# A change to a kernel

A Trainium2 kernel in raw Bass. Each change is traced through the code before it is run; then its result is given, and at the end why.

## The inputs

From the reference program:

~~~python
kernel_name = 'mk_adaln_d1_jaxref_r8_d6f58e'
~~~

The reference program's inputs, by name, type and shape:

~~~text
L0_attn_x: float32 [4, 512, 128]
L0_attn_w_qkv: float32 [384, 128]
L0_attn_b_qkv: float32 [384]
L0_attn_w_out: float32 [128, 128]
L0_attn_b_out: float32 [128]
L0_attn_q_gamma: float32 [16, 8]
L0_attn_k_gamma: float32 [16, 8]
L0_ffn_w_gate: float32 [352, 128]
L0_ffn_w_up: float32 [352, 128]
L0_ffn_w_down: float32 [128, 352]
L0_c: float32 [4, 128]
L0_wmod: float32 [128, 768]
~~~

## The kernel

This version passes the check below. Parts that the changes do not touch are left out, as marked.

~~~python
from contextlib import ExitStack
import numpy as np
import concourse.bass as bass
from concourse import mybir
F32 = mybir.dt.float32
BF16 = mybir.dt.bfloat16
I32 = mybir.dt.int32
ALU = mybir.AluOpType
ACT = mybir.ActivationFunctionType
AX = mybir.AxisListType
P = 128
QB = 16
LN_EPS = 1e-5
# ... lines 14 to 20 left out
LN1_STATS, LN1_RSTD, LN1_APPLY, X_TURN, X_MODULATE = 0, 1, 2, 3, 4
PROJECT = (5, 13)
# ... lines 23 to 33 stand in the diff
W_SCALE, W_ROUND, W_TURN, W_COPY = (25, 27, 29), (26, 28, 30), (8, 10, 12), (9, 11, 13)
def rope_tables(length, heads, dim):
    half = dim // 2
    inv = (1.0 / ROPE_THETA ** (np.arange(half, dtype=np.float32) / half)).astype(np.float32)
# ... lines 38 to 43 left out
def adaln_block(nc, x_in, w_qkv, b_qkv, w_out, b_out, q_gamma, k_gamma, w_gate, w_up, w_down, c_in, w_mod, out):
    B, L, C = x_in.shape
    H, D = q_gamma.shape
    I = w_gate.shape[0]
    T = L // P
    G = H // 4
    U = G * T
    NI = (I + P - 1) // P
    IH = I // 2
    IL = I - (NI - 1) * P
    NX, NH = C // QB, I // QB
    SLOTS = 6
    K_ROWS = 96
    STACK_LOADS = 2 * 3
    MAX_ROW = SLOTS * D
    CONSTS = 7
    SCALE = 1.0 / float(np.sqrt(np.float32(D)))
    assert C == P and H * D == P and L == 512 and I % (2 * QB) == 0
    ctx = ExitStack()
    with ctx:
        def sb(name, shape, dt=F32):
            return ctx.enter_context(nc.sbuf_tensor(name, shape, dt))
        def psum(name, shape, dt=F32):
            return ctx.enter_context(nc.psum_tensor(name, shape, dt))
        def sem(name):
            return ctx.enter_context(nc.semaphore(name))
# ... lines 70 to 80 left out
        parts_dram = nc.dram_tensor("parts_scratch", (2, 3, D, H, L), BF16, kind="Internal").ap()
        x_sb = sb("x_sb", [P, B, T, C])
# ... lines 83 to 102 left out
        modb = sb("modb", [P, B, 4, C])
# ... lines 104 to 109 left out
        mv = sb("mv", [P, 2, T, 2])
        lnv = sb("lnv", [P, 2, T])
        rstd = sb("rstd", [P, 2, T])
# ... lines 113 to 121 left out
        q_stack = sb("q_stack", [K_ROWS, 2, H, L], BF16)
        k_stack = sb("k_stack", [K_ROWS, 2, H, L], BF16)
        v_sb = sb("v_sb", [P, 2, T * H, 32])
        probs = sb("probs", [P, 4, 2, L])
        oT = sb("oT", [P, L])
        den = sb("den", [P, T * 4])
        o_tok = sb("o_tok", [P, T, C])
        xr = sb("xr", [P, 2, T, C])
        attn_out = sb("attn_out", [P, T, C])
        o_cT = attn_out[:, :, :].rearrange("p t c -> p (t c)")
        x2 = sb("x2", [P, 2, T, C])
        mod_t1, mod_t2 = x2[:, 0], x2[:, 1]
        WQ = T * C
        n2 = sb("n2", [P, T, C])
        h2 = n2[:, :, :].rearrange("p t c -> p (t c)")
        amax = sb("amax", [P, WQ // QB])
# ... lines 138 to 143 left out
        xq = h2
        xqT = sb("xqT", [P, L])
# ... lines 146 to 153 left out
        hq = sb("hq", [P, NI * P])
        hqT = sb("hqT", [P, NI, P])
        ffn_out = sb("ffn_out", [P, C])
        sc = psum("scores", [P, 2, 2, L])
        ps_o = psum("ps_o", [P, L])
        ps_p = psum("ps_p", [P, L])
        ps_t = psum("ps_t", [P, L])
# ... lines 161 to 177 left out
        s_ln2_stats, s_ln2_rstd = sem("ln2_stats_ready"), sem("ln2_rstd_ready")
# ... lines 179 to 182 left out
        s_t_full, s_t_free = sem("tail_bank_full"), sem("tail_bank_free")
# ... lines 184 to 193 left out
        s_pv = sem("pv_done")
        s_ot = sem("o_copied")
        s_xr = sem("residual_base_ready")
        s_x2 = sem("x2_ready")
        s_h2 = sem("h2_ready")
        s_qa = sem("quant_scaled")
        s_qb = sem("quant_rounded")
        s_sig_e, s_sig_c, s_sig = sem("sigmoid_exp_done"), sem("sigmoid_capped"), sem("sigmoid_done")
        s_hid = sem("hidden_ready")
        s_mx_full, s_mx_free = sem("max_scores_full"), sem("max_scores_free")
        s_mx_step = sem("max_split_step")
        s_mx_turned, s_mx_parts, s_mx_stored = sem("max_turned"), sem("max_parts_ready"), sem("max_rows_stored")
        s_y = sem("y_ready")
        s_out = [sem(f"output_stored_{i}") for i in range(2)]
        P0, T0, F0 = 2, B, 3
        XT_USE, Q_USE, QSS_USE, K_USE, KSS_USE, V_USE = range(6)
        FIRST_ORDER = (XT_USE, Q_USE, K_USE, V_USE, QSS_USE, KSS_USE)
        def parts_done(p, s, i=2):
            return 3 * (2 * p + s) + i + 1
# ... lines 213 to 216 left out
        def p_bank(p, i):
            if p == 0 and i in (K_USE, KSS_USE):
                return ps_o
            return ps_f if p == 0 and i == V_USE else ps_p
        def project_at(p, s):
# ... lines 222 to 266 stand in the diff
            return 3 + q_order[key]
        block = ctx.enter_context(nc.Block())
        @block.sync
        def _(sp):
            sp.dma_start(x_sb[:, 0], x_in[0].rearrange("(t p) c -> p t c", p=P)).then_inc(s_x[0], 16)
            sp.dma_start(ident[:, :], ident_dram).then_inc(s_w, 16)
            sp.dma_start(w_rows[:, 0:3, :], w_qkv.rearrange("(i p) c -> p i c", p=C)).then_inc(s_w, 16)
            sp.dma_start(w_rows[:, 3, :], w_out).then_inc(s_w, 16)
            sp.dma_start(cT[:, :], c_in.rearrange("b c -> c b"), allow_slow_non_contiguous=True).then_inc(s_small, 16)
            sp.dma_start(wmod, w_mod).then_inc(s_small, 16)
# ... lines 277 to 300 left out
            def store_parts(p, s):
# ... lines 302 to 312 left out
                src = parts_dram[s].rearrange("a d h n -> a d (h n)")
                for first, count, q_part in ((0, 3, 0), (3, 2, 1), (5, 1, 2)):
                    rows = stack[first * D:(first + count) * D, par].rearrange("r h n -> r (h n)")
                    if s:
                        sp.dma_start(rows, src[0:count].rearrange("a d m -> (a d) m")).then_inc(s_stack[par], 16)
                    else:
                        same = src[q_part].unsqueeze(0).broadcast_to([count, D, H * L])
                        sp.dma_start(rows, same).then_inc(s_stack[par], 16)
            def max_rows(b):
                sp.wait_ge(s_mx_parts, b + 1)
                for i in range(3):
                    row = q_stack[MAX_ROW + i:MAX_ROW + i + 1, b % 2].rearrange("o h (t n) -> o (h t) n", t=T)
                    sp.dma_start(row, max_parts[:, i, :]).then_inc(s_mx_stored, 16)
            def store_out(f, t):
                sp.wait_ge(s_y, T * f + t + 1)
                sp.dma_start(out[f, t * P:(t + 1) * P, :], x2[:, f % 2, t, :]).then_inc(s_out[f % 2], 16)
            for b in range(-1, B + 2):
                if b == 0:
                    sp.wait_ge(s_flag, 1)
                    unsafe = sp.value_load(flag[0:1, 0:1], min_val=0, max_val=1)
                if 0 <= b < B:
                    with sp.If(unsafe > 0):
                        max_rows(b)
                for tick in range(2 * U):
                    for s in range(2):
                        if b + 1 < B and tick == project_at(b + 1, s) + PARTS:
# ... lines 339 to 348 stand in the diff
        def _(pe):
            def bank(full, free, use):
                if use:
                    pe.wait_ge(free, use)
# ... lines 353 to 366 left out
            def ffn_weights(i):
                pe.wait_ge(s_qb, i + 1)
                bank(s_f_full, s_f_free, i)
                for n in range(NI):
                    at = (i * NI + n) * P
# ... lines 372 to 394 left out
            def values(p):
                if p:
                    pe.wait_ge(s_rms_read, 2 * p + 2)
                for t in range(T):
                    ins = pe.matmul(p_bank(p, V_USE)[:, t * P:(t + 1) * P], hT[:, t * P:(t + 1) * P], w_T[:, 2, :],
# ... lines 400 to 414 stand in the diff
                if b:
                    pe.wait_ge(s_exp, 2 * U * b)
                for h in range(H):
                    if H * b + h:
                        pe.wait_ge(s_mx_free, H * b + h)
                    for t in range(T):
                        ins = pe.matmul(sc[:, t // 2, t % 2, :], q_stack[0:MAX_ROW, b % 2, h, t * P:(t + 1) * P],
                                        k_stack[0:MAX_ROW, b % 2, h, :], start=True, stop=True)
                    ins.then_inc(s_mx_full, 1)
                pe.wait_ge(s_mx_free, H * (b + 1))
# ... lines 425 to 465 stand in the diff
                psum_bank, _, free, _, need = ffn_bank(f, key, t)
                if need:
# ... lines 468 to 475 stand in the diff
            def hq_turn(f, t):
                pe.wait_ge(s_qb, quant(f, t) + 1)
                out_bank = ffn_use(f, "h", t)
                for n in range(NI):
                    ins = pe.transpose(out_bank[:, n * P:(n + 1) * P], hq[:, n * P:(n + 1) * P], ident[:, :])
                ins.then_inc(s_f_full, 1)
            def down(f, t):
                pe.wait_ge(s_f_free, ffn_bank(f, "h", t)[3] + 1)
                out_bank = ffn_use(f, "d", t)
                for n in range(NI):
                    ins = pe.matmul(out_bank[:, 0:C], hqT[:, n, :], wd_T[:, n, :], start=(n == 0), stop=(n == NI - 1))
                ins.then_inc(s_f_full, 1)
            for b in range(-1, B + 2):
# ... lines 489 to 496 left out
                for tick in range(2 * U):
                    u, second = divmod(tick, 2)
                    if 0 <= b < B:
                        if not second and u + 1 < U:
                            scores(b, u + 1, 0)
# ... lines 502 to 510 stand in the diff
                        for s in range(2):
                            if tick == project_at(b + 1, s):
# ... lines 513 to 516 left out
                            values(b + 1)
                    if b == 0 and tick in MOD_ROWS:
# ... lines 519 to 541 stand in the diff
            def link(ins):
                nonlocal steps
                steps += 1
                ins.then_inc(s_act, 1)
                act.wait_ge(s_act, steps)
            act.preload_act_table_set("natural_log_exp_and_others")
            act.wait_ge(s_small, 32)
            act.activation(sil_e[:, :], cT[:, :], ACT.Exp, scale=-1.0).then_inc(s_sil_e, 1)
# ... lines 550 to 560 stand in the diff
                               scale=1.0 / D).then_inc(s_rms_read, 1)
                act.wait_ge(s_rms_read, 2 * p + s + 1)
                act.activation(rms_inv[:, s, :], rms_inv[:, s, :], ACT.Exp, scale=-0.5).then_inc(s_rms, 1)
            def softmax_exp(b, u, j):
                n = 2 * (U * b + u) + j
                act.wait_ge(s_sc, n + 1)
                if n >= 4:
                    act.wait_ge(s_pv, n // 2 - 1)
                act.activation(probs[:, n % 4], sc[:, j], ACT.Exp).then_inc(s_exp, 1)
            def copy_gate_up(f, t, half):
                psum_bank, full, free, n, _ = ffn_bank(f, f"g{half}", t)
                act.wait_ge(full, n + 1)
                if T * f + t >= 2 and half == 0:
                    act.wait_ge(s_hid, T * f + t - 1)
                act.activation(gu[:, t % 2, :, half * IH:(half + 1) * IH],
                               psum_bank[:, 0:2 * IH].rearrange("p (a n) -> p a n", a=2), ACT.Copy).then_inc(free, 1)
                if half:
                    act.wait_ge(free, n + 1)
                    act.activation(sig[:, t % 2], gu[:, t % 2, 0, :], ACT.Exp, scale=-1.0).then_inc(s_sig_e, 1)
            def sigmoid(f, t):
                act.wait_ge(s_sig_c, T * f + t + 1)
                link(act.activation(sig[:, t % 2], sig[:, t % 2], ACT.Ln, bias=1.0))
                act.activation(sig[:, t % 2], sig[:, t % 2], ACT.Exp, scale=-1.0).then_inc(s_sig, 1)
            for b in range(-1, B + 2):
                for n in range(2) if 0 <= b < B else ():
                    softmax_exp(b, 0, n)
                for tick in range(2 * U):
                    if 0 <= b < B and tick + 2 < 2 * U:
                        softmax_exp(b, tick // 2 + 1, tick % 2)
                    if b + 1 < B:
                        if tick == LN1_RSTD:
                            norm_rstd(0, b + 1)
                        for s in range(2):
                            if tick == project_at(b + 1, s) + RMS:
# ... lines 595 to 609 stand in the diff
            def link(ins):
                nonlocal steps
                steps += 1
                ins.then_inc(s_dve, 1)
                dve.wait_ge(s_dve, steps)
            dve.memset(q_stack[:, 0].rearrange("p h n -> p (h n)").bitcast(F32), 0.0).then_inc(s_q0, 1)
# ... lines 616 to 630 left out
            dve.tensor_copy(w_T[:, :, :].rearrange("p i c -> p (i c)"), ps_p[:, :]).then_inc(s_w_T, 1)
            dve.wait_ge(s_p_full, 2)
            dve.tensor_copy(shift_a[:, :], ps_p[:, 0:B])
            dve.tensor_scalar(scale_a[:, :], ps_p[:, B:2 * B], 1.0, None, ALU.add).then_inc(s_mod_a, 1)
            dve.wait_ge(s_mod_a, 1)
            def score_bound():
                dve.wait_ge(s_const, 16 * CONSTS)
                link(dve.tensor_tensor(gam_rows[0:1, 0, :], gam_rows[0:1, 0, :], gam_rows[0:1, 1, :], ALU.mult))
                link(dve.tensor_reduce(bound[0:1, 0:1], gam_rows[0:1, 0, :], AX.X, ALU.max, apply_absolute_value=True))
# ... lines 640 to 650 stand in the diff
                dve.wait_ge(s_ln1_rstd, p + 1)
                for t in range(T):
                    ins = dve.tensor_scalar(xn[:, t, :], x_sb[:, p, t, :], mv[:, 0, t, 0:1], rstd[:, 0, t:t + 1],
                                            ALU.subtract, ALU.mult)
                ins.then_inc(s_xn, 1)
            def x_modulate(p):
                dve.wait_ge(s_p_full, p_use(p, XT_USE) + 1)
                dve.tensor_scalar(hT[:, :], ps_p[:, :], scale_a[:, p:p + 1], shift_a[:, p:p + 1],
                                  ALU.mult, ALU.add).then_inc(s_hT, 1)
# ... lines 660 to 672 left out
            def normalise(p, s):
# ... lines 674 to 684 left out
                ins = dve.tensor_tensor(rest[:, :], normed, parts[:, s, 0, :], ALU.subtract)
# ... lines 686 to 693 left out
            def values(p):
# ... lines 695 to 701 left out
                for t in range(T):
                    ins = dve.tensor_tensor(v_sb[:, p % 2, t * H:(t + 1) * H, 0:D],
# ... lines 704 to 720 left out
            def quant_scale(src, blocks, count):
                slot = count % 2
                if count >= 2:
                    dve.wait_ge(s_qb, count - 1)
                n = blocks * QB
                s3 = src.rearrange("p (b k) -> p b k", k=QB)
                wide = lambda a: a.unsqueeze(2).broadcast_to([P, blocks, QB])
                link(dve.tensor_reduce(amax[:, 0:blocks], s3, AX.X, ALU.max, apply_absolute_value=True))
                dve.tensor_scalar(bscale[:, slot, 0:blocks], amax[:, 0:blocks], 1.0 / 6.0, 1e-12, ALU.mult, ALU.max)
                link(dve.tensor_scalar(bshrunk[:, 0:blocks], amax[:, 0:blocks], TIE_DOWN / 6.0, 1e-12 * TIE_DOWN,
                                       ALU.mult, ALU.max))
                link(dve.reciprocal(brecip[:, 0:blocks], bshrunk[:, 0:blocks]))
                link(dve.tensor_tensor(qn[:, slot, 0:n].rearrange("p (b k) -> p b k", k=QB), s3,
                                       wide(brecip[:, 0:blocks]), ALU.mult))
                link(dve.tensor_scalar(qm[:, slot, 0:n].bitcast(I32), qn[:, slot, 0:n].bitcast(I32), EXP_MASK, None,
                                       ALU.bitwise_and))
                dve.tensor_scalar(qm[:, slot, 0:n], qm[:, slot, 0:n], 1.0, HALF_STEP, ALU.max, ALU.mult).then_inc(s_qa, 1)
# ... lines 738 to 748 left out
            def row_maxima(b):
# ... lines 750 to 756 left out
                dve.tensor_copy(max_turned[:, :], sc[0:H * T, 0, 0, 0:P]).then_inc(s_mx_step, 1)
# ... lines 758 to 763 left out
                dve.tensor_copy(max_parts[:, 1, :], max_rest[:, :]).then_inc(s_mx_step, 1)
# ... lines 765 to 804 stand in the diff
            def hidden(f, t):
                dve.wait_ge(s_sig, T * f + t + 1)
                link(dve.tensor_tensor(hid[:, :], gu[:, t % 2, 0, :], sig[:, t % 2], ALU.mult))
                dve.tensor_tensor(hid[:, :], gu[:, t % 2, 1, :], hid[:, :], ALU.mult).then_inc(s_hid, 1)
                dve.wait_ge(s_hid, T * f + t + 1)
                quant_scale(hid[:, :], NH, quant(f, t))
            def copy_hq(f, t):
                psum_bank, full, free, n, _ = ffn_bank(f, "h", t)
                dve.wait_ge(full, n + 1)
                dve.tensor_copy(hqT[:, :, :].rearrange("p n c -> p (n c)"), psum_bank[:, 0:NI * P]).then_inc(free, 1)
            def gate_out(f, t):
                psum_bank, full, free, n, _ = ffn_bank(f, "d", t)
                dve.wait_ge(full, n + 1)
                if T * f + t:
                    dve.wait_ge(s_y, T * f + t)
                dve.tensor_tensor(ffn_out[:, :], psum_bank[:, 0:C], modb[:, f, 3, :], ALU.mult).then_inc(free, 1)
            for b in range(-1, B + 2):
# ... lines 822 to 824 left out
                if 0 <= b < B:
# ... lines 826 to 851 stand in the diff
                            x_modulate(p)
# ... lines 853 to 863 left out
                    if b == 0 and tick in W_SCALE:
# ... lines 865 to 891 stand in the diff
            def link(ins):
                nonlocal steps
                steps += 1
                ins.then_inc(s_pool, 1)
                pool.wait_ge(s_pool, steps)
# ... lines 897 to 916 left out
            def square(p, s):
# ... lines 918 to 920 left out
                pool.tensor_tensor(rot_sq[:, s, :], rot[:, s, :], rot[:, s, :], ALU.mult).then_inc(s_sq, 1)
# ... lines 922 to 926 left out
            def residual_base(p):
                if p == 0:
                    pool.wait_ge(s_mod, 1)
# ... lines 930 to 940 stand in the diff
                    pool.wait_ge(s_qb, count)
                pool.wait_ge(s_qa, count + 1)
                link(pool.tensor_tensor(qr[:, 0:n], qn[:, slot, 0:n], qm[:, slot, 0:n], ALU.add))
                link(pool.tensor_tensor(qr[:, 0:n], qr[:, 0:n], qm[:, slot, 0:n], ALU.subtract))
                pool.tensor_tensor(dst.rearrange("p (b k) -> p b k", k=QB), qr[:, 0:n].rearrange("p (b k) -> p b k", k=QB),
                                   bscale[:, slot, 0:blocks].unsqueeze(2).broadcast_to([P, blocks, QB]),
                                   ALU.mult).then_inc(s_qb, 1)
            def add_residual(f, t):
                _, _, free, n, _ = ffn_bank(f, "d", t)
                pool.wait_ge(free, n + 1)
# ... lines 951 to 969 stand in the diff
                                square(b + 1, s)
# ... lines 971 to 999 left out
~~~

## The check

Each version is built for the chip and then run in the instruction-level simulator with its race detector on. The run must end, and the outputs must be finite and agree with the reference within bounds. A version can fail by a data race, a semaphore race, a deadlock, NaN or inf, wrong values, a read of memory that it has not written, or a refusal by the build. The simulator fills memory that was never written with NaN and refuses most reads of bytes that still belong to an earlier tile.

## Change 1, to the kernel above

~~~diff
--- before.py
+++ after.py
@@ -23,11 +23,12 @@
 FIRST_PROJECT = (5, 6)
 TERMS, SQUARE, SUM_SQUARES, RMS, NORMALISE, SPLIT, PARTS = 1, 2, 5, 6, 7, 9, 10
 VALUES, FIRST_VALUES, BOUND = 21, 7, 9
-TAIL_COPY, TAIL_TURN, TAIL_DIVIDE = 0, 1, 2
-CHANNELS_TURN, CHANNELS_COPY, PROJECT_OUT, GATE_A, RESIDUAL = 3, 4, 5, 6, 7
-LN2_STATS, LN2_RSTD, LN2_APPLY = 8, 9, 10
-XQ_SCALE, XQ_ROUND, XQ_TURN, XQ_COPY = 13, 15, 19, 20
-TILE_FIRST, TILE_PITCH, LATE_PITCH = 21, 8, 4
+COPY, TURN, DIVIDE, C_TURN, C_COPY, PROJECT_OUT, GATE_A, RESIDUAL = range(8)
+LN2_STATS, LN2_RSTD, LN2_APPLY, XQ_SCALE, XQ_ROUND, XQ_TURN, XQ_COPY, FIRST, PITCH = range(8, 17)
+WHOLE = (0, 1, 2, 3, 4, 5, 6, 7, 8, 9, 10, 13, 15, 20, 20, 22, 8)
+BEFORE_LAST = (0, 1, 2, 3, 4, 5, 6, 7, 8, 9, 10, 13, 15, 19, 20, 21, 4)
+HALF_1 = (0, 1, 2, 3, 4, 5, 6, 7, 8, 9, 10, 11, 12, 15, 16, 17, 4)
+HALF_2 = (0, 1, 2, 3, 4, 5, 6, 7, 8, 9, 10, 11, 12, 15, 16, 17, 4)
 GATE_UP, GU_COPY, CAP, SIGMOID, HIDDEN, ROUND = (0, 2), (1, 3), 4, 5, 6, 8
 H_TURN, H_COPY, DOWN, GATE_B, ADD, STORE = 12, 13, 14, 15, 16, 17
 MOD_ROWS, CLEAR_SECOND, MOD_FINISH, BASE_0 = (1, 3, 5, 7), 8, 11, 16
@@ -222,45 +223,57 @@
             return (PROJECT if p else FIRST_PROJECT)[s]
         def values_at(p):
             return VALUES if p else FIRST_VALUES
-        def tile_at(f, t):
-            return TILE_FIRST + (TILE_PITCH if f < B - 2 else LATE_PITCH) * t
-        def following(b, tick):
-            return [(f, 2 * U * (b - 1 - f) + tick) for f in (b - 2, b - 1) if 0 <= f < B]
+        jobs = [(b, 0, T) for b in range(B - 1)] + [(B - 1, 0, T // 2), (B - 1, T // 2, T // 2)]
+        J = len(jobs)
+        stages = [WHOLE] * (B - 2) + [BEFORE_LAST, HALF_1, HALF_2]
+        def units_done(j, g):
+            b, t0, nt = jobs[j]
+            return U * b + G * t0 + nt * (g + 1)
+        def groups_due(b, tick, stage):
+            return [(j, g) for j in range(J) for g in range(G)
+                    if 2 * U * b + tick - 2 * units_done(j, g) == stages[j][stage]]
+        def jobs_due(b, tick, stage):
+            return [j for j in range(J) if 2 * U * b + tick - 2 * units_done(j, G - 1) == stages[j][stage]]
+        def tiles_due(b, tick, after):
+            return [(f, t0 + i) for j, (f, t0, nt) in enumerate(jobs) for i in range(nt)
+                    if 2 * U * b + tick - 2 * units_done(j, G - 1) == stages[j][FIRST] + stages[j][PITCH] * i + after]
         t_order, f_order, g_order, q_order = {}, {}, {}, {}
         for b in range(B + 2):
             for tick in range(2 * U):
-                for g in range(G - 1):
-                    if b < B and tick == 2 * T * (g + 1) + TAIL_TURN:
-                        t_order[b, "g", g] = len(t_order)
-                for f, r in following(b, tick):
-                    for key, at in (((f, "g", G - 1), TAIL_TURN), ((f, "c"), CHANNELS_TURN), ((f, "p"), PROJECT_OUT),
-                                    ((f, "x"), XQ_TURN)):
-                        if r == at:
-                            t_order[key] = len(t_order)
-                    if r == XQ_SCALE:
-                        q_order[f, "x"] = len(q_order)
-                    for t in range(T):
-                        for key, at in (("g0", GATE_UP[0]), ("g1", GATE_UP[1]), ("h", H_TURN), ("d", DOWN)):
-                            if r == tile_at(f, t) + at:
-                                order = g_order if key[0] == "g" and f >= B - 2 else f_order
-                                order[f, key, t] = len(order)
-                        if r == tile_at(f, t) + HIDDEN:
-                            q_order[f, t] = len(q_order)
+                for j, g in groups_due(b, tick, TURN):
+                    t_order[j, "g", g] = len(t_order)
+                for key, stage in (("c", C_TURN), ("p", PROJECT_OUT), ("x", XQ_TURN)):
+                    for j in jobs_due(b, tick, stage):
+                        t_order[j, key] = len(t_order)
+                for j in jobs_due(b, tick, XQ_SCALE):
+                    q_order[j, "x"] = len(q_order)
+                for key, after in (("g0", GATE_UP[0]), ("g1", GATE_UP[1]), ("h", H_TURN), ("d", DOWN)):
+                    for f, t in tiles_due(b, tick, after):
+                        order = g_order if key[0] == "g" and f >= B - 2 else f_order
+                        order[f, key, t] = len(order)
+                for f, t in tiles_due(b, tick, HIDDEN):
+                    q_order[f, t] = len(q_order)
         def ffn_bank(f, key, t):
             gate = key[0] == "g" and f >= B - 2
             order, base = (g_order, 0) if gate else (f_order, F0)
             full, free = (s_g_full, s_g_free) if gate else (s_f_full, s_f_free)
             late = (sc[:, 0, 0], sc[:, 0, 1], sc[:, 1, 0], sc[:, 1, 1]) if gate else (ps_f[:, :], ps_o[:, :], ps_t[:, :])
-            def bank_of(f, k):
-                if f == B - 1:
+            def bank_of(f, t, k):
+                if f == B - 1 and t >= T // 2:
                     return k % len(late)
                 return len(late) if gate else 0
             n = order[f, key, t]
-            mine = bank_of(f, n)
-            before = [i for (g, _, _), i in order.items() if i < n and bank_of(g, i) == mine]
+            mine = bank_of(f, t, n)
+            before = [i for (g, _, u), i in order.items() if i < n and bank_of(g, u, i) == mine]
             need = base + 1 + max(before) if before else base
-            bank = ps_p[:, :] if gate and f < B - 1 else late[mine]
+            bank = ps_p[:, :] if mine == 4 else late[mine]
             return bank, full, free, base + n, need
+        def job_of(f, t):
+            return max(j for j in range(J) if jobs[j][0] == f and jobs[j][1] <= t)
+        def o_columns(j, g):
+            n = jobs[j][2] * P
+            at = g * n % L
+            return slice(at, at + n)
         def t_use(*key):
             return T0 + t_order[key]
         def quant(*key):
@@ -339,10 +352,8 @@
                             store_parts(b + 1, s)
                     if b == 0 and tick == CLEAR_SECOND + 1:
                         load_ffn_weights()
-                    for f, r in following(b, tick):
-                        for t in range(T):
-                            if r == tile_at(f, t) + STORE:
-                                store_out(f, t)
+                    for f, t in tiles_due(b, tick, STORE):
+                        store_out(f, t)
             for i in range(2):
                 sp.wait_ge(s_out[i], 16 * T * ((B - i + 1) // 2))
         @block.tensor
@@ -400,15 +411,24 @@
                                     start=True, stop=True)
                 ins.then_inc(s_p_full, 1)
             def scores(b, u, j):
-                g, kt, n = u // T, u % T, 2 * (U * b + u) + j
+                n = 2 * (U * b + u) + j
                 if u == 0 and j == 0:
                     pe.wait_ge(s_stack[b % 2], 16 * STACK_LOADS * (b // 2 + 1))
                 if n >= 2:
                     pe.wait_ge(s_exp, n - 1)
-                for i in range(2):
-                    h = 4 * g + 2 * j + i
-                    ins = pe.matmul(sc[:, j, i, :], k_stack[:, b % 2, h, kt * P:(kt + 1) * P],
-                                    q_stack[:, b % 2, h, :], start=True, stop=True)
+                if b < B - 1:
+                    g, kt = u // T, u % T
+                    for i in range(2):
+                        h = 4 * g + 2 * j + i
+                        ins = pe.matmul(sc[:, j, i, :], k_stack[:, b % 2, h, kt * P:(kt + 1) * P],
+                                        q_stack[:, b % 2, h, :], start=True, stop=True)
+                else:
+                    half, g, kt = 2 * u // U, u * 2 // T % G, 2 * u % T + j
+                    for i in range(4):
+                        h, at = 4 * g + i, i % 2 * (L // 2)
+                        ins = pe.matmul(sc[:, j, i // 2, at:at + L // 2], k_stack[:, b % 2, h, kt * P:(kt + 1) * P],
+                                        q_stack[:, b % 2, h, half * (L // 2):(half + 1) * (L // 2)],
+                                        start=True, stop=True)
                 ins.then_inc(s_sc, 1)
             def row_maxima(b):
                 pe.wait_ge(s_stack[b % 2], 16 * STACK_LOADS * (b // 2 + 1))
@@ -425,41 +445,58 @@
                 pe.transpose(sc[0:H * T, 0, 0, 0:P], neg_max[:, :], ident[:, :]).then_inc(s_mx_turned, 1)
                 pe.wait_ge(s_mx_stored, 16 * 3 * (b + 1))
             def weigh_values(b, u):
-                g, kt, n = u // T, u % T, U * b + u
+                n = U * b + u
                 pe.wait_ge(s_exp, 2 * n + 2)
                 if u == 0:
                     pe.wait_ge(s_v, b + 1)
-                if kt == 0 and G * b + g:
-                    pe.wait_ge(s_ot, G * b + g)
-                for i in range(4):
-                    ins = pe.matmul(ps_o[32 * i:32 * i + 32, :], v_sb[:, b % 2, kt * H + 4 * g + i, :],
-                                    probs[:, (2 * n + i // 2) % 4, i % 2, :], start=(kt == 0), stop=(kt == T - 1))
+                if b < B - 1:
+                    g, kt = u // T, u % T
+                    if kt == 0 and G * b + g:
+                        pe.wait_ge(s_ot, G * b + g)
+                    for i in range(4):
+                        ins = pe.matmul(ps_o[32 * i:32 * i + 32, :], v_sb[:, b % 2, kt * H + 4 * g + i, :],
+                                        probs[:, (2 * n + i // 2) % 4, i % 2, :], start=(kt == 0), stop=(kt == T - 1))
+                else:
+                    half, g = 2 * u // U, u * 2 // T % G
+                    if 2 * u % T == 0:
+                        pe.wait_ge(s_ot, G * (b + half) + g - (1 if g else 0))
+                    for j in range(2):
+                        kt = 2 * u % T + j
+                        for i in range(4):
+                            at = i % 2 * (L // 2)
+                            ins = pe.matmul(ps_o[32 * i:32 * i + 32, o_columns(b + half, g)],
+                                            v_sb[:, b % 2, kt * H + 4 * g + i, :],
+                                            probs[:, (2 * n + j) % 4, i // 2, at:at + L // 2],
+                                            start=(kt == 0), stop=(kt == T - 1))
                 ins.then_inc(s_pv, 1)
-            def group_turn(b, g):
-                if b == 0 and g == 0:
+            def group_turn(j, g):
+                if j == 0 and g == 0:
                     pe.wait_ge(s_const, 16 * CONSTS)
-                pe.wait_ge(s_ot, G * b + g + 1)
-                bank(s_t_full, s_t_free, t_use(b, "g", g))
+                pe.wait_ge(s_ot, G * j + g + 1)
+                bank(s_t_full, s_t_free, t_use(j, "g", g))
                 width = 4 * (D + 1)
-                for t in range(T):
+                for t in range(jobs[j][2]):
                     ins = pe.matmul(ps_t[:, t * width:(t + 1) * width], oT[:, t * P:(t + 1) * P], sel[:, :],
                                     start=True, stop=True)
                 ins.then_inc(s_t_full, 1)
-            def channels_turn(b):
-                bank(s_t_full, s_t_free, t_use(b, "c"))
-                for t in range(T):
+            def channels_turn(j):
+                _, t0, nt = jobs[j]
+                bank(s_t_full, s_t_free, t_use(j, "c"))
+                for t in range(t0, t0 + nt):
                     ins = pe.transpose(ps_t[:, t * P:(t + 1) * P], o_tok[:, t, :], ident[:, :])
                 ins.then_inc(s_t_full, 1)
-            def project_out(b):
-                bank(s_t_full, s_t_free, t_use(b, "p"))
-                for t in range(T):
+            def project_out(j):
+                _, t0, nt = jobs[j]
+                bank(s_t_full, s_t_free, t_use(j, "p"))
+                for t in range(t0, t0 + nt):
                     ins = pe.matmul(ps_t[:, t * P:(t + 1) * P], o_cT[:, t * P:(t + 1) * P], w_T[:, 3, :],
                                     start=True, stop=True)
                 ins.then_inc(s_t_full, 1)
-            def xq_turn(f):
-                pe.wait_ge(s_qb, quant(f, "x") + 1)
-                bank(s_t_full, s_t_free, t_use(f, "x"))
-                for t in range(T):
+            def xq_turn(j):
+                _, t0, nt = jobs[j]
+                pe.wait_ge(s_qb, quant(j, "x") + 1)
+                bank(s_t_full, s_t_free, t_use(j, "x"))
+                for t in range(t0, t0 + nt):
                     ins = pe.transpose(ps_t[:, t * P:(t + 1) * P], xq[:, t * C:(t + 1) * C], ident[:, :])
                 ins.then_inc(s_t_full, 1)
             def ffn_use(f, key, t):
@@ -468,8 +505,8 @@
                     pe.wait_ge(free, need)
                 return psum_bank
             def gate_up(f, t, half):
-                if t == 0 and half == 0:
-                    pe.wait_ge(s_t_free, t_use(f, "x") + 1)
+                if half == 0:
+                    pe.wait_ge(s_t_free, t_use(job_of(f, t), "x") + 1)
                 out_bank = ffn_use(f, f"g{half}", t)
                 pe.matmul(out_bank[:, 0:2 * IH], xqT[:, t * P:(t + 1) * P], wgu[:, half].rearrange("p a n -> p (a n)"),
                           start=True, stop=True).then_inc(ffn_bank(f, f"g{half}", t)[1], 1)
@@ -502,9 +539,8 @@
                             scores(b, u + 1, 1)
                         if second:
                             weigh_values(b, u)
-                        for g in range(G - 1):
-                            if tick == 2 * T * (g + 1) + TAIL_TURN:
-                                group_turn(b, g)
+                    for j, g in groups_due(b, tick, TURN):
+                        group_turn(j, g)
                     if b + 1 < B:
                         if tick == X_TURN:
                             x_turn(b + 1)
@@ -519,23 +555,16 @@
                         mod_rows(MOD_ROWS.index(tick))
                     if b == 1 and tick in W_TURN:
                         ffn_weights(W_TURN.index(tick))
-                    for f, r in following(b, tick):
-                        if r == TAIL_TURN:
-                            group_turn(f, G - 1)
-                        if r == CHANNELS_TURN:
-                            channels_turn(f)
-                        if r == PROJECT_OUT:
-                            project_out(f)
-                        if r == XQ_TURN:
-                            xq_turn(f)
-                        for t in range(T):
-                            for half in range(2):
-                                if r == tile_at(f, t) + GATE_UP[half]:
-                                    gate_up(f, t, half)
-                            if r == tile_at(f, t) + H_TURN:
-                                hq_turn(f, t)
-                            if r == tile_at(f, t) + DOWN:
-                                down(f, t)
+                    for stage, step in ((C_TURN, channels_turn), (PROJECT_OUT, project_out), (XQ_TURN, xq_turn)):
+                        for j in jobs_due(b, tick, stage):
+                            step(j)
+                    for half in range(2):
+                        for f, t in tiles_due(b, tick, GATE_UP[half]):
+                            gate_up(f, t, half)
+                    for f, t in tiles_due(b, tick, H_TURN):
+                        hq_turn(f, t)
+                    for f, t in tiles_due(b, tick, DOWN):
+                        down(f, t)
         @block.scalar
         def _(act):
             steps = 0
@@ -550,11 +579,11 @@
             def mod_copy(b):
                 act.wait_ge(s_t_full, b + 1)
                 act.activation(modb[:, b].rearrange("p a c -> p (a c)"), ps_t[:, :], ACT.Copy).then_inc(s_t_free, 1)
-            def norm_rstd(which, n):
+            def norm_rstd(which, n, t0=0, nt=T):
                 stats, ready = ((s_ln1_stats, s_ln1_rstd), (s_ln2_stats, s_ln2_rstd))[which]
                 act.wait_ge(stats, n + 1)
-                link(act.activation(lnv[:, which], mv[:, which, :, 1], ACT.Ln, bias=LN_EPS))
-                act.activation(rstd[:, which], lnv[:, which], ACT.Exp, scale=-0.5).then_inc(ready, 1)
+                link(act.activation(lnv[:, which, t0:t0 + nt], mv[:, which, t0:t0 + nt, 1], ACT.Ln, bias=LN_EPS))
+                act.activation(rstd[:, which, t0:t0 + nt], lnv[:, which, t0:t0 + nt], ACT.Exp, scale=-0.5).then_inc(ready, 1)
             def rms(p, s):
                 act.wait_ge(s_p_full, p_use(p, (QSS_USE, KSS_USE)[s]) + 1)
                 act.activation(rms_inv[:, s, :], p_bank(p, (QSS_USE, KSS_USE)[s])[:, :], ACT.Ln, bias=RMS_EPS,
@@ -595,15 +624,13 @@
                                 rms(b + 1, s)
                     if b == 0 and tick - 1 in MOD_ROWS:
                         mod_copy(MOD_ROWS.index(tick - 1))
-                    for f, r in following(b, tick):
-                        if r == LN2_RSTD:
-                            norm_rstd(1, f)
-                        for t in range(T):
-                            for half in range(2):
-                                if r == tile_at(f, t) + GU_COPY[half]:
-                                    copy_gate_up(f, t, half)
-                            if r == tile_at(f, t) + SIGMOID:
-                                sigmoid(f, t)
+                    for j in jobs_due(b, tick, LN2_RSTD):
+                        norm_rstd(1, j, *jobs[j][1:])
+                    for half in range(2):
+                        for f, t in tiles_due(b, tick, GU_COPY[half]):
+                            copy_gate_up(f, t, half)
+                    for f, t in tiles_due(b, tick, SIGMOID):
+                        sigmoid(f, t)
         @block.vector
         def _(dve):
             steps = 0
@@ -640,11 +667,11 @@
                 dve.tensor_scalar(flag[:, :], bound[0:1, 0:1], SAFE_SCORE / (D * SCALE), None,
                                   ALU.is_gt).then_inc(s_flag, 1)
                 link(dve.tensor_scalar(gam[:, 0:1], gam[:, 0:1], SCALE, None, ALU.mult))
-            def layer_stats(which, n, src):
-                for t in range(T):
+            def layer_stats(which, src, t0=0, nt=T):
+                for t in range(t0, t0 + nt):
                     ins = dve.bn_stats(st[:, which, t, :], src[:, t, :])
                 link(ins)
-                for t in range(T):
+                for t in range(t0, t0 + nt):
                     ins = dve.bn_aggr(mv[:, which, t, :], st[:, which, t, :])
                 ins.then_inc((s_ln1_stats, s_ln2_stats)[which], 1)
             def ln1_apply(p):
@@ -765,40 +792,60 @@
                 dve.wait_ge(s_mx_step, 4 * b + 4)
                 dve.tensor_tensor(max_parts[:, 2, :], max_rest[:, :], max_parts[:, 1, :],
                                   ALU.subtract).then_inc(s_mx_parts, 1)
-            def copy_o(b, g):
-                dve.wait_ge(s_pv, U * b + T * (g + 1))
-                if G * b + g:
-                    last = t_use(b, "g", g - 1) if g else t_use(b - 1, "g", G - 1)
+            def copy_o(j, g):
+                n = jobs[j][2] * P
+                dve.wait_ge(s_pv, units_done(j, g))
+                if G * j + g:
+                    last = t_use(j, "g", g - 1) if g else t_use(j - 1, "g", G - 1)
                     dve.wait_ge(s_t_full, last + 1)
-                dve.tensor_copy(oT[:, :], ps_o[:, :]).then_inc(s_ot, 1)
-            def divide(b, g):
-                dve.wait_ge(s_t_full, t_use(b, "g", g) + 1)
-                o = ps_t[:, 0:T * 4 * (D + 1)].rearrange("p (t j r) -> p t j r", t=T, j=4)
-                link(dve.reciprocal(den[:, :].rearrange("p (t j o) -> p t j o", t=T, o=1), o[:, :, :, D:D + 1]))
-                dst = o_tok[:, :, 4 * D * g:4 * D * (g + 1)].rearrange("p t (j d) -> p t j d", d=D)
-                wide = den[:, :].rearrange("p (t j o) -> p t j o", t=T, o=1).broadcast_to([P, T, 4, D])
-                dve.tensor_tensor(dst, o[:, :, :, 0:D], wide, ALU.mult).then_inc(s_t_free, 1)
-            def channels_copy(b):
-                dve.wait_ge(s_t_full, t_use(b, "c") + 1)
-                if b:
-                    dve.wait_ge(s_x2, b)
-                dve.tensor_copy(o_cT, ps_t[:, :]).then_inc(s_t_free, 1)
-            def gate_a(b):
-                dve.wait_ge(s_t_full, t_use(b, "p") + 1)
-                dve.tensor_tensor(attn_out[:, :, :], ps_t[:, :].rearrange("p (t c) -> p t c", t=T),
-                                  modb[:, b, 0, :].unsqueeze(1).broadcast_to([P, T, C]), ALU.mult).then_inc(s_t_free, 1)
-            def ln2_apply(f):
-                dve.wait_ge(s_ln2_rstd, f + 1)
-                if f:
-                    dve.wait_ge(s_t_full, t_use(f - 1, "x") + 1)
-                for t in range(T):
-                    ins = dve.scalar_tensor_tensor(n2[:, t, :], x2[:, f % 2, t, :], mv[:, 1, t, 0:1], modb[:, f, 2, :],
+                dve.tensor_copy(oT[:, 0:n], ps_o[:, o_columns(j, g)]).then_inc(s_ot, 1)
+            def divide(j, g):
+                _, t0, nt = jobs[j]
+                dve.wait_ge(s_t_full, t_use(j, "g", g) + 1)
+                o = ps_t[:, 0:nt * 4 * (D + 1)].rearrange("p (t j r) -> p t j r", t=nt, j=4)
+                inverse = den[:, 0:nt * 4].rearrange("p (t j o) -> p t j o", t=nt, o=1)
+                link(dve.reciprocal(inverse, o[:, :, :, D:D + 1]))
+                dst = o_tok[:, t0:t0 + nt, 4 * D * g:4 * D * (g + 1)].rearrange("p t (j d) -> p t j d", d=D)
+                dve.tensor_tensor(dst, o[:, :, :, 0:D], inverse.broadcast_to([P, nt, 4, D]), ALU.mult).then_inc(s_t_free, 1)
+            def channels_copy(j):
+                _, t0, nt = jobs[j]
+                dve.wait_ge(s_t_full, t_use(j, "c") + 1)
+                if j:
+                    dve.wait_ge(s_x2, j)
+                at = slice(t0 * P, (t0 + nt) * P)
+                dve.tensor_copy(o_cT[:, at], ps_t[:, at]).then_inc(s_t_free, 1)
+            def gate_a(j):
+                b, t0, nt = jobs[j]
+                dve.wait_ge(s_t_full, t_use(j, "p") + 1)
+                at = slice(t0, t0 + nt)
+                dve.tensor_tensor(attn_out[:, at, :], ps_t[:, :].rearrange("p (t c) -> p t c", t=T)[:, at, :],
+                                  modb[:, b, 0, :].unsqueeze(1).broadcast_to([P, nt, C]), ALU.mult).then_inc(s_t_free, 1)
+            def ln2_stats(j):
+                b, t0, nt = jobs[j]
+                dve.wait_ge(s_x2, j + 1)
+                layer_stats(1, x2[:, b % 2], t0, nt)
+            def ln2_apply(j):
+                b, t0, nt = jobs[j]
+                dve.wait_ge(s_ln2_rstd, j + 1)
+                if j:
+                    dve.wait_ge(s_t_full, t_use(j - 1, "x") + 1)
+                for t in range(t0, t0 + nt):
+                    ins = dve.scalar_tensor_tensor(n2[:, t, :], x2[:, b % 2, t, :], mv[:, 1, t, 0:1], modb[:, b, 2, :],
                                                    ALU.subtract, ALU.mult)
                 link(ins)
-                for t in range(T):
-                    ins = dve.scalar_tensor_tensor(n2[:, t, :], n2[:, t, :], rstd[:, 1, t:t + 1], modb[:, f, 1, :],
+                for t in range(t0, t0 + nt):
+                    ins = dve.scalar_tensor_tensor(n2[:, t, :], n2[:, t, :], rstd[:, 1, t:t + 1], modb[:, b, 1, :],
                                                    ALU.mult, ALU.add)
                 ins.then_inc(s_h2, 1)
+            def xq_scale(j):
+                _, t0, nt = jobs[j]
+                dve.wait_ge(s_h2, j + 1)
+                quant_scale(h2[:, t0 * C:(t0 + nt) * C], nt * NX, quant(j, "x"))
+            def xq_copy(j):
+                _, t0, nt = jobs[j]
+                dve.wait_ge(s_t_full, t_use(j, "x") + 1)
+                at = slice(t0 * P, (t0 + nt) * P)
+                dve.tensor_copy(xqT[:, at], ps_t[:, at]).then_inc(s_t_free, 1)
             def cap(f, t):
                 dve.wait_ge(s_sig_e, T * f + t + 1)
                 dve.tensor_scalar(sig[:, t % 2], sig[:, t % 2], SIG_CAP, None, ALU.min).then_inc(s_sig_c, 1)
@@ -826,26 +873,20 @@
                     with dve.If(unsafe > 0):
                         row_maxima(b)
                 for tick in range(2 * U):
-                    if 0 <= b < B:
-                        for g in range(G - 1):
-                            if tick == 2 * T * (g + 1) + TAIL_COPY:
-                                copy_o(b, g)
-                            if tick == 2 * T * (g + 1) + TAIL_DIVIDE:
-                                divide(b, g)
-                    for f, r in following(b, tick):
-                        if r == TAIL_COPY:
-                            copy_o(f, G - 1)
-                        if r == TAIL_DIVIDE:
-                            divide(f, G - 1)
-                        if r == CHANNELS_COPY:
-                            channels_copy(f)
-                        if r == GATE_A:
-                            gate_a(f)
+                    for stage, step in ((COPY, copy_o), (DIVIDE, divide)):
+                        for j, g in groups_due(b, tick, stage):
+                            step(j, g)
+                    for stage, step in ((C_COPY, channels_copy), (GATE_A, gate_a), (XQ_COPY, xq_copy)):
+                        for j in jobs_due(b, tick, stage):
+                            step(j)
+                    for after, step in ((H_COPY, copy_hq), (GATE_B, gate_out), (CAP, cap)):
+                        for f, t in tiles_due(b, tick, after):
+                            step(f, t)
                     if b + 1 < B:
                         p = b + 1
                         if tick == LN1_STATS and p:
                             dve.wait_ge(s_x[p], 16)
-                            layer_stats(0, p, x_sb[:, p])
+                            layer_stats(0, x_sb[:, p])
                         if tick == LN1_APPLY:
                             ln1_apply(p)
                         if tick == X_MODULATE:
@@ -865,27 +906,11 @@
                         ffn_weight_scale(W_SCALE.index(tick))
                     if b == 1 and tick in W_COPY:
                         ffn_weight_copy(W_COPY.index(tick))
-                    for f, r in following(b, tick):
-                        if r == LN2_STATS:
-                            dve.wait_ge(s_x2, f + 1)
-                            layer_stats(1, f, x2[:, f % 2])
-                        if r == LN2_APPLY:
-                            ln2_apply(f)
-                        if r == XQ_SCALE:
-                            dve.wait_ge(s_h2, f + 1)
-                            quant_scale(h2, T * NX, quant(f, "x"))
-                        if r == XQ_COPY:
-                            dve.wait_ge(s_t_full, t_use(f, "x") + 1)
-                            dve.tensor_copy(xqT[:, :], ps_t[:, :]).then_inc(s_t_free, 1)
-                        for t in range(T):
-                            if r == tile_at(f, t) + CAP:
-                                cap(f, t)
-                            if r == tile_at(f, t) + HIDDEN:
-                                hidden(f, t)
-                            if r == tile_at(f, t) + H_COPY:
-                                copy_hq(f, t)
-                            if r == tile_at(f, t) + GATE_B:
-                                gate_out(f, t)
+                    for stage, step in ((LN2_STATS, ln2_stats), (LN2_APPLY, ln2_apply), (XQ_SCALE, xq_scale)):
+                        for j in jobs_due(b, tick, stage):
+                            step(j)
+                    for f, t in tiles_due(b, tick, HIDDEN):
+                        hidden(f, t)
         @block.gpsimd
         def _(pool):
             steps = 0
@@ -930,11 +955,14 @@
                 pool.wait_ge(s_x[p], 16)
                 link(pool.tensor_tensor(xr[:, p % 2], x_sb[:, p], gate_bo[:, p, :].unsqueeze(1).broadcast_to([P, T, C]),
                                         ALU.add))
-            def residual(b):
+            def residual(j):
+                b, t0, nt = jobs[j]
                 if b >= 2:
                     pool.wait_ge(s_out[b % 2], 16 * T * (b // 2))
-                pool.wait_ge(s_t_free, t_use(b, "p") + 1)
-                pool.tensor_tensor(x2[:, b % 2], attn_out[:, :, :], xr[:, b % 2], ALU.add).then_inc(s_x2, 1)
+                pool.wait_ge(s_t_free, t_use(j, "p") + 1)
+                at = slice(t0, t0 + nt)
+                pool.tensor_tensor(x2[:, b % 2, at, :], attn_out[:, at, :], xr[:, b % 2, at, :],
+                                   ALU.add).then_inc(s_x2, 1)
             def quant_round(dst, blocks, count):
                 n, slot = blocks * QB, count % 2
                 if count:
@@ -951,19 +979,18 @@
                 pool.tensor_tensor(x2[:, f % 2, t, :], ffn_out[:, :], x2[:, f % 2, t, :], ALU.add).then_inc(s_y, 1)
             for b in range(-1, B + 2):
                 for tick in range(2 * U):
-                    for f, r in following(b, tick):
-                        if r == RESIDUAL:
-                            residual(f)
-                        if r == XQ_ROUND:
-                            quant_round(xq, T * NX, quant(f, "x"))
-                        for t in range(T):
-                            if r == tile_at(f, t) + ROUND:
-                                if T * f + t:
-                                    last = ffn_bank(f, "h", t - 1) if t else ffn_bank(f - 1, "h", T - 1)
-                                    pool.wait_ge(last[1], last[3] + 1)
-                                quant_round(hq[:, 0:I], NH, quant(f, t))
-                            if r == tile_at(f, t) + ADD:
-                                add_residual(f, t)
+                    for j in jobs_due(b, tick, RESIDUAL):
+                        residual(j)
+                    for j in jobs_due(b, tick, XQ_ROUND):
+                        _, t0, nt = jobs[j]
+                        quant_round(xq[:, t0 * C:(t0 + nt) * C], nt * NX, quant(j, "x"))
+                    for f, t in tiles_due(b, tick, ROUND):
+                        if T * f + t:
+                            last = ffn_bank(f, "h", t - 1) if t else ffn_bank(f - 1, "h", T - 1)
+                            pool.wait_ge(last[1], last[3] + 1)
+                        quant_round(hq[:, 0:I], NH, quant(f, t))
+                    for f, t in tiles_due(b, tick, ADD):
+                        add_residual(f, t)
                     if b + 1 < B:
                         for s in range(2):
                             if tick == project_at(b + 1, s) + SQUARE:
~~~

### Trace

1. The diff, hunk by hunk.
   - Constants: the tail stages become index names. Four tuples (WHOLE, BEFORE_LAST, HALF_1, HALF_2) give their ticks.
   - Schedule: `jobs` splits batch B-1 into two half jobs. `t_order`, `f_order`, `g_order`, `q_order`, `ffn_bank`, `job_of` and `o_columns` are recomputed.
   - SP: `store_out` runs from `tiles_due`.
   - PE: the last batch's `scores` puts 4 heads × 256 queries in `sc[:, j]`. `weigh_values` writes half of `ps_o`, with a looser `s_ot` wait. The turns take a job.
   - ACT: `norm_rstd` takes a tile range. The loops are reordered: all gate/up copies, then sigmoids.
   - DVE: copy, divide, channel, gate, LN2 and quantise steps take jobs (`oT`, `den`, `o_tok`, `attn_out`, `n2`, `xqT`). The dispatch order changes.
   - Pool: `residual` and `quant_round` take jobs.

2. Sizes. L = 512 gives T = 4. `MAX_ROW + 3 <= 96` forces D below 16, so with H·D = 128, D = 8 gives H = 16, G = 4, U = 16 and 32 ticks per batch. This fits the constants: W_ROUND reaches tick 30, and WHOLE's last tick is 22 + 24 + 17 = 63, the end of two 32-tick windows. D = 4 would also meet the assert, but pitch 8 × 4 tiles = 32 matches one batch, so G = 4 is taken.

3. Is the half-batch unit mapping right? For b = B-1, `half = 2*u//16`, `g = u*2//4 % 4`, `2*u % 4 + j`. Trip u=0 gives half 0, g 0, kt 0/1. Trip u=1 gives kt 2/3. Trip u=9 gives half 1, g 0, kt 2/3. Trip u=15 gives half 1, g 3, kt 2/3. `units_done` for the first half is 16(B-1) + 2(g+1), and for the second 16(B-1) + 8 + 2(g+1), ending at 16B. `s_pv` rises once per unit, so `copy_o` waits for the right count. The probs columns `[(2n+j)%4, i//2, at]` match the place scores wrote. This closes.

4. Does the looser wait on `ps_o` protect data? It is `s_ot >= G*(b+half) + g - (1 if g else 0)`. For g=2 it requires the copy of g=0, whose columns 0:256 are about to be rewritten. For g=0 of half 1 it requires all four earlier copies. The bytes are safe. `start=True` clears bits over the whole bank × quadrant (the Trainium skill, PSUM page), but group g-1 has issued its last matmul and matmuls finish in program order, so no sum is lost.

5. Can PE and DVE touch that bank together? Group g=1 writes columns 256:512 while `copy_o(j, 0)` may still read columns 0:256, since the wait for g=1 is only G*j. The same PSUM page says a TensorE write and a VectorE read on one bank × quadrant collide even at disjoint columns. Nothing printed orders the pair. The next weighing also needs `s_exp >= 2n+2`, and each exp covers 1024 elements, so a 256-column copy often ends first. This fault depends on timing, and stays open.

6. `ps_t` order in window B-1. HALF_1 copies fall at ticks 4, 8, 12, 16, turns at 5, 9, 13, 17, divides at 6, 10, 14, 18. HALF_2 turns fall at 21, 25, 29, 33. At tick 5 both PE and `t_order` place (J-2, g0) before B-2's projection, and DVE at tick 6 divides, then runs `gate_a`. At tick 19 c(J-2) precedes x(B-2), and DVE at tick 20 frees them in that order. At tick 21 the turn of (J-1, g0) precedes p(J-2). These agree, and `s_t_free` does not stall here.

7. Feed-forward tiles, counted from the start of window B-1.
   - BEFORE_LAST has base 0, FIRST 21, PITCH 4: batch B-2 tiles start at 21, 25, 29, 33.
   - HALF_1 has base 2·8 = 16, FIRST 17: tiles (B-1, 0) and (B-1, 1) start at 33 and 37.
   - HALF_2 has base 32: tiles start at 49 and 53.
   
   So (B-2, 3) and (B-1, 0) start on the same tick, 33. Do the two-slot and single buffers survive that?

8. ACT at tick 34, two classes of work due.
   - GU_COPY[0] = 1: `tiles_due(b, tick, 1)` yields (B-2, 3) and (B-1, 0), both starting at 33.
   - SIGMOID = 5: the tile starting at 29, (B-2, 2), is due.
   
   The new code runs `for half in range(2): ... copy_gate_up(f, t, half)` first, then `sigmoid(f, t)`.

9. What does the copy for (B-1, 0) wait on? `if T * f + t >= 2 and half == 0: act.wait_ge(s_hid, T * f + t - 1)`. With f = B-1, t = 0 the value is 4(B-1) - 1. `hidden` raises `s_hid` once per tile, in tile order, so that count is reached only after `hidden(B-2, 2)`, since 4(B-2) + 3 = 4(B-1) - 1.

10. What does `hidden(B-2, 2)` wait on? `dve.wait_ge(s_sig, T * f + t + 1)` = 4(B-2) + 3. `s_sig` rises once per `sigmoid`, so it needs `sigmoid(B-2, 2)`. That call stands on ACT's own queue at tick 34, behind the blocked wait. Could it have been issued earlier? Its only call site is `tiles_due(b, tick, SIGMOID)`, which gives 29 + 5 = 34. No.
   The cycle is: ACT waits on `s_hid`, DVE's `hidden` waits on `s_sig`, and its increment is behind ACT's wait. ACT's instruction stream is sequential, so no timing opens it.

11. Was this safe at pitch 4 alone? The copy of tile t falls at 22+4t and needs hidden of t-2 at 19+4t, whose sigmoid is at 18+4t, before the copy. So the stall needs the zero pitch between the two jobs.

12. Later places. The same coincidence puts both h turns at tick 45, both `copy_hq` at 46 and both downs at 47. `hqT` is one buffer, so (B-1, 0) would overwrite (B-2, 3) before its `down`: wrong values. This lies behind the stall. `xqT` columns 0:256, rewritten at tick 32, do not touch tile 3's columns 384:512, so that closes.

13. Weighing. The ACT/DVE cycle of steps 8 to 10 is certain on every schedule. The shared `ps_o` bank of step 5 comes earlier in the program but needs an overlap in time, or a detector that works by bank. The `hqT` overwrite is never reached. The forecast is that the run hangs with ACT waiting for `s_hid` at 4(B-1) - 1, a bank conflict being the main alternative.

Verdict before the run: it deadlocks (chance of passing: 3 in 100).

### Result

The version failed with a data race.

~~~text
PsumBankConflict: PSUM bank conflict (core 0): PE WRITE(ps_o) and the earlier DVE READ(ps_o) both use PSUM bank 4, partitions 0-31, and nothing orders them: the earlier instruction is DVE instruction #328 and engine PE is only synchronized with DVE instructions through #327.
Prior Instruction I-3439 : DVE TensorCopy wait:S[tail_bank_full]>=22 out=[dt.float32@oT_set:[[512, 128], [1, 256]]] in=[dt.float32@ps_o_set:[[512, 128], [1, 256]]]  update:S[o_copied]++1
Current Instruction I-1526 :  PE Matmult wait:S[o_copied]>=12 out=[dt.float32@ps_o_set+256:[[512, 32], [1, 256]]] in=[dt.float32@probs_set:[[4096, 128], [1, 256]], dt.float32@v_sb_set+2176:[[4096, 128], [1, 32]]] start_tensor_calc=True stop_tensor_calc=False tile_size=(128, 32) tile_position=(0, 0) 
~~~

## Trying a fix

Step 5: `o_copied` >= 12 starts group 1's `ps_o+256` write without the copy making it 13. The wait must count every earlier copy. Steps 8 to 12 need HALF_1's FIRST at 21. Pool's tick-23 `residual` also awaits (1, 3)'s store, whose add follows at 30.

~~~diff
--- before.py
+++ after.py
@@ -28,5 +28,5 @@
 WHOLE = (0, 1, 2, 3, 4, 5, 6, 7, 8, 9, 10, 13, 15, 20, 20, 22, 8)
 BEFORE_LAST = (0, 1, 2, 3, 4, 5, 6, 7, 8, 9, 10, 13, 15, 19, 20, 21, 4)
-HALF_1 = (0, 1, 2, 3, 4, 5, 6, 7, 8, 9, 10, 11, 12, 15, 16, 17, 4)
+HALF_1 = (0, 1, 2, 3, 4, 5, 6, 7, 8, 9, 10, 11, 12, 15, 16, 21, 4)
 HALF_2 = (0, 1, 2, 3, 4, 5, 6, 7, 8, 9, 10, 11, 12, 15, 16, 17, 4)
 GATE_UP, GU_COPY, CAP, SIGMOID, HIDDEN, ROUND = (0, 2), (1, 3), 4, 5, 6, 8
@@ -460,5 +460,5 @@
                     half, g = 2 * u // U, u * 2 // T % G
                     if 2 * u % T == 0:
-                        pe.wait_ge(s_ot, G * (b + half) + g - (1 if g else 0))
+                        pe.wait_ge(s_ot, G * (b + half) + g)
                     for j in range(2):
                         kt = 2 * u % T + j
@@ -959,5 +959,5 @@
                 b, t0, nt = jobs[j]
                 if b >= 2:
-                    pool.wait_ge(s_out[b % 2], 16 * T * (b // 2))
+                    pool.wait_ge(s_out[b % 2], 16 * (T * (b // 2) - (t0 + nt < T)))
                 pool.wait_ge(s_t_free, t_use(j, "p") + 1)
                 at = slice(t0, t0 + nt)
~~~

The copy at tick 4(g+1) precedes the next weighing and needs only an earlier turn, so the full wait closes the bank conflict without a cycle. Last-batch tiles now start at 37, 41, 49, 53, after 33. The first half waits for 48, three stores; the fourth store follows that wait through Pool's add, so it cannot fill the count. Left-out lines, such as the call of `residual_base`, remain the main risk. Chance of passing: 76 in 100.

The patched version passed the check.

The run confirms the three edits together; none was tested alone, and the patched version was not run on a chip. The full wait cures the conflict and gives up the copy's overlap with the next weighing; `copy_o` and `weigh_values` still use `o_columns`, but its alternating halves no longer let the two overlap. The forecast says the copy "needs only an earlier turn", but it also waits for `s_pv`. That FIRST must be 21 is not shown: other values were not run.

## Why change 1 failed

The deciding rule is on the Trainium skill's PSUM page: two engines must be kept apart by bank × quadrant, not by address. `o_columns` gives disjoint columns of one bank, so the relaxed wait protects bytes only. Before the change, `pe.wait_ge(s_ot, G * b + g)` covered the previous group's copy.

The rule for the two stalls is about queue order: a wait must not need work that stands later on the same engine's queue. Before the change, a batch's `residual` ran in the next window, after the store of the last tile that used its half of `x2`, and `sigmoid` was never behind a copy that needed it.

A chip would be exposed to the bank conflict too. If the accesses overlap, the page gives PSUM_COLLISION and mostly wrong data for the reader. Whether they overlap in time is not run.

The trace in hindsight. Step 5 found the exact pair, but left it open because "a 256-column copy often ends first". Step 13 then ranked it below the hang as needing "an overlap in time, or a detector that works by bank". That was the error. The check has a race detector, which asks for an ordering, and the printed waits give none. The place also comes first: group 1 of the first half is weighed at tick 5 of window B-1, the stall at tick 34.

The cycle of steps 8 to 10 recounts correctly but is not run, since the race ended the run. The patched version lacks it: the copy of (B-1, 0) at tick 38 follows `sigmoid(B-2, 2)` at 34.

The trace missed an earlier stall. WHOLE puts tile 3 of batch B-3 at tick 14 of window B-1, so its `add_residual` is at 30. The first half's `residual` at 23 waits on the same Pool queue for that tile's store. DVE's `ln2_stats` at 24 then waits for that `residual`, and ACT's `sigmoid` of (B-2, 0) at 26 waits for DVE's `cap` at 25. So ACT would not reach tick 34, and step 13 is also wrong to call the cycle of steps 8 to 10 certain on every schedule and to forecast a hang with ACT waiting for `s_hid` at 4(B-1) - 1. This too is counted from the code, and no run showed it.

The patched version also lacks the coincidence of step 12: its two h turns are at 45 and 49.

To carry over. When a change splits a PSUM tensor into column halves and loosens a wait, check that the other engine's last access to that bank × quadrant is still ordered. If nothing orders it, count it as certain for an ordering-based checker and rank it by program position. When it also moves a step earlier, recount each wait of that step against what stands later on its own queue.
